# A change to a kernel

A Trainium2 kernel in raw Bass. Each change is traced through the code before it is run; then its result is given, and at the end why.

## The inputs

The reference program's inputs, by name, type and shape:

~~~text
x: float32 [8, 512, 512]
ctx_768: float32 [8, 512, 384]
L0_attn_ln_gamma: float32 [512]
L0_attn_ln_beta: float32 [512]
L0_attn_w_qkv: float32 [512, 3072]
L0_attn_w_out: float32 [1024, 512]
L0_attn_log_temp: float32 [1]
L0_xattn_Wq: float32 [512, 512]
L0_xattn_bq: float32 [512]
L0_xattn_Wk: float32 [384, 512]
L0_xattn_bk: float32 [512]
L0_xattn_Wv: float32 [384, 512]
L0_xattn_bv: float32 [512]
L0_xattn_Wo: float32 [512, 512]
L0_xattn_bo: float32 [512]
L0_ffn_W_fc: float32 [2048, 512]
L0_ffn_b_fc: float32 [2048]
L0_ffn_A_fc: float32 [16, 512]
L0_ffn_B_fc: float32 [2048, 16]
L0_ffn_W_proj: float32 [512, 2048]
L0_ffn_b_proj: float32 [512]
L0_ffn_A_proj: float32 [16, 2048]
L0_ffn_B_proj: float32 [512, 16]
~~~

## The kernel

This version passes the check below. Parts that the changes do not touch are left out, as marked.

~~~python
from contextlib import ExitStack
import numpy as np
import concourse.bass as bass
from concourse import mybir
P = 128
F32, BF16, F16 = mybir.dt.float32, mybir.dt.bfloat16, mybir.dt.float16
I8, I32 = mybir.dt.int8, mybir.dt.int32
ALU = mybir.AluOpType
ACT = mybir.ActivationFunctionType
AX = mybir.AxisListType
ABSMAX = bass.bass_isa.ReduceOp.absmax
NB, T, D = 8, 512, 512
NT, KC = T // P, D // P
H, DH = 16, 64
INNER = H * DH
PAIRS = INNER // P
QKV_UNITS = 2 * PAIRS + 2 * NT
DC, CC = 384, 384 // P
XD = 32
G = P // XD
# ... lines 21 to 23 left out
LN_EPS = 1e-5
CLAMP = 10000.0
# ... lines 26 to 32 stand in the diff
START_AT = tuple((0, 2, 4)[n % 3] for n in range(2 * LEAD))
CLIP_SPAN = 64.0
# ... lines 35 to 39 left out
class Chain:
    def __init__(self, eng, sem, per, at, base=0):
        self.eng, self.sem, self.per, self.at, self.n, self.base = eng, sem, per, at, 0, base
    def step(self, ins):
        self.n += 1
        ins.then_inc(self.sem, 1)
    def wait(self):
        self.eng.wait_ge(self.sem, self.at * self.per + self.base + self.n)
    def link(self, ins):
        self.step(ins)
        self.wait()
    def end(self):
        assert self.n == self.per, (self.n, self.per)
def decoder(nc, x, ctx_768, g_ln, b_ln, w_qkv, w_out, log_temp, Wq, bq, Wk, bk, Wv, bv, Wo, bo,
            W_fc, b_fc, A_fc, B_fc, W_proj, b_proj, A_proj, B_proj, out):
    tok = lambda a: a.rearrange("(t p) d -> p t d", p=P)
    col = lambda a: a.rearrange("(k p) -> p k", p=P)
    chunk = lambda a: a.rearrange("(k p) n -> p k n", p=P)
# ... lines 58 to 63 left out
    x1_scr = scratch("x1_scr", (NB, P, NT, D), F32)
    half_scr = [scratch(f"half{n}_scr", (NB * KC, P, T), F16) for n in range(4)]
    v_scr = scratch("v_scr", (NB * KC, P, NT, P), F32)
# ... lines 67 to 69 left out
    x2_scr = scratch("x2_scr", (NB, P, NT, D), F32)
    with ExitStack() as ctx:
        def sb(name, shape, dt):
# ... lines 73 to 79 stand in the diff
            def __init__(self, at=0):
                self.at = at
            def __call__(self, dt, *dims):
                size = {F32: 4, I32: 4, BF16: 2, F16: 2, I8: 1}[dt]
                n = int(np.prod(dims))
                words = (n * size + 3) // 4
                a = arena[:, self.at:self.at + words]
                self.at += words
                assert self.at <= ARENA, self.at
                if dt != F32:
                    a = a.bitcast(dt)
                a = a[:, 0:n]
                if len(dims) == 2:
                    return a.rearrange("p (a b) -> p a b", a=dims[0])
                if len(dims) == 3:
                    return a.rearrange("p (a b c) -> p a b c", a=dims[0], b=dims[1])
                if len(dims) == 4:
                    return a.rearrange("p (a b c d) -> p a b c d", a=dims[0], b=dims[1], c=dims[2])
                return a
        ident = sb("ident", [P, P], F32)
        identb = sb("identb", [P, P], BF16)
        identh = sb("identh", [P, P], F16)
# ... lines 102 to 104 left out
        scale = sb("scale", [P, 12], F32)
# ... lines 106 to 113 left out
        C_QKV, C_DOTS, C_O, C_Y, NEG_SD, C_OFF, C_FC, C_PROJ, B_FCS, B_PROJS, C_HW = range(11)
# ... lines 115 to 117 left out
        bet = sb("bet", [P, KC], F32)
# ... lines 119 to 134 left out
        dve_step = sem("dve_step")
# ... lines 136 to 138 left out
        def S(name):
            if name not in names:
                names[name] = sem(name)
            return names[name]
# ... lines 143 to 169 left out
            "rs_tile": H * NT,
            **{f"dq_stored{s}": 16 for s in range(4)},
        }
        def hold(e):
            e.sem_inc(S(f"held_{e.engine.name}"), 1)
# ... lines 175 to 177 left out
        def batches(e, body):
            with e.Fori(0, NB // 2) as j:
                body(j * 2, 0)
                body(j * 2 + 1, 1)
        def batches_peeled(e, body):
            for b in (0, 1):
                body(b, b)
            with e.Fori(1, NB // 2 - 1) as j:
                body(j * 2, 0)
                body(j * 2 + 1, 1)
            for b in (NB - 2, NB - 1):
                body(b, b % 2)
        def through(e, body):
            body(0, 0)
            with e.Fori(0, NB // 2 - 1) as j:
# ... lines 193 to 195 left out
        def is_batch(b, n):
            return isinstance(b, int) and b == n
        def ahead(e, load, store):
            load(0, 0)
            with e.Fori(0, NB // 2 - 1) as j:
# ... lines 201 to 206 left out
        cB = Carve()
        xB = cB(F32, 2, NT, D)
        hB = cB(F32, 2, KC, T)
        wqkv_f = cB(F32, KC, 3 * INNER)
# ... lines 211 to 226 stand in the diff
        hqC = cC(BF16, 2, KC, T)
        cD = Carve()
        hqD = cD(BF16, 2, KC, T)
        q8D = cD(I8, 8, T)
        qkvD = cD(BF16, 2, QKV_UNITS, T)
        cE = Carve()
        qE = cE(BF16, PAIRS, T)
        kE = cE(BF16, PAIRS, T)
        dq8 = cE(I8, 4, NT, T)
        ymax = cE(F32, 4, NT)
        m8 = cE(I8, 4, NT)
        negm_b = cE(F32, 2, H * NT)
        sum_b = cE(F32, 2, H * NT)
        e_dump = cE(BF16, 2 * NT, T)
        cF = Carve(max(cD.at, cE.at))
        floor_row = cF(F32, T)
        sum_back = cF(F32, NB * H * NT)
        log_sum = cF(F32, NB * H * NT)
        cG = Carve()
# ... lines 246 to 250 left out
        negm_g = cG(F32, 2, H * NT)
        KEPT = NB * PAIRS - PAIRS // 2
# ... lines 253 to 258 stand in the diff
                return oG_last[:, m, :] if m < PAIRS // 2 else oG[:, n - PAIRS // 2, :]
            return oG[:, n, :] if isinstance(n, int) else oG[:, bass.ds(n, 1), :].rearrange("p a t -> p (a t)")
        PT = [bank[:, 2 * s:2 * s + 2, :].rearrange("p a b -> p (a b)").bitcast(BF16)
              .rearrange("p (j i) -> p j i", j=NT) for s in (0, 1)]
        cH = Carve(NT * INNER)
# ... lines 264 to 266 left out
        cI = Carve(cH.at)
        Wq_s = cI(F32, KC, D)
        bq16 = cI(F32, KC)
        x1_odd = cI(F32, NT, D)
        y8 = cI(I8, NT, D)
        assert cI.at <= cG.at - KEPT * T
        x1_of = [Carve(at)(F32, NT, D) for at in (NT * INNER // 2, 0, NT * INNER, NT * INNER + NT * D)]
        x1_of[1] = x1_odd
        assert NT * INNER + 2 * NT * D <= cH.at
        cQ = Carve(cG.at - KEPT * T + NB * NT * D)
        x1T = cQ(F32, 2, KC, T)
        q32 = cQ(F32, KC, T)
        q_halves = cQ(F16, 2, 2, KC, T)
        cX = Carve()
        X_END = ARENA - 42 * 256
# ... lines 282 to 332 left out
        assert cW.at <= ARENA - 42 * 256
        cK = Carve(ARENA - 42 * 256)
        Wo_s = cK(F32, KC, D)
        bo_s = cK(F32, D)
        oK = cK(F32, 2, KC, T)
        xK = cK(F32, 2, NT, D)
# ... lines 339 to 342 left out
        def _(sp):
            with nc.allow_non_contiguous_dma(reason="one column of 512 numbers"):
                sp.dma_start(gam[:, :], col(g_ln)).then_inc(const_in, 16)
                sp.dma_start(bet[:, :], col(b_ln)).then_inc(const_in, 16)
            sp.dma_start(ltemp[:, :], log_temp.rearrange("(a b) -> a b", a=1).broadcast_to([P, 1])
# ... lines 348 to 350 left out
            def load_x(b):
                sp.dma_start(xB[:, b % 2], tok(x[b])).then_inc(S(f"x_in{b % 2}"), 16)
# ... lines 353 to 366 stand in the diff
                    sp.wait_ge(S("h8_done"), b - 1)
                sp.dma_start(hC[:, b % 2], h_scr[b]).then_inc(S(f"h_in{b % 2}"), 16)
# ... lines 369 to 371 left out
            for b in range(NB):
# ... lines 373 to 379 stand in the diff
                if b == NB - 1:
                    sp.wait_ge(S("z_turned"), NB * NT)
# ... lines 382 to 394 stand in the diff
                rows = lambda w, r: w.rearrange("(p a) d -> p (a d)", p=P)[:, KC * D * r:KC * D * (r + 1)]
# ... lines 396 to 406 left out
            def at4(scr, b):
# ... lines 408 to 416 stand in the diff
            def store_qkv(b, par):
# ... lines 418 to 423 left out
            def load_pair(b, p):
                sp.wait_ge(S("rs_tile"), (b * H + 2 * p + 2) * NT)
                src = at4(qkv_scr, b)
                sp.dma_start(qE[:, p, :], src[:, p, :]).then_inc(S(f"sc_in{p}"), 16)
                sp.dma_start(kE[:, p, :], src[:, PAIRS + p, :]).then_inc(S(f"sc_in{p}"), 16)
            def store_dq(b, h):
# ... lines 430 to 444 stand in the diff
            def load_dq(b, h):
# ... lines 446 to 457 left out
            def heads_dma(b, par):
                more = not is_batch(b, NB - 1)
# ... lines 460 to 472 left out
            sp.dma_start(Wq_s, chunk(Wq)).then_inc(S("wI_in"), 16)
            with nc.allow_non_contiguous_dma(reason="a column of 512 numbers"):
                sp.dma_start(bq16, col(bq)).then_inc(S("wI_in"), 16)
# ... lines 476 to 480 left out
            for b in range(NB):
                sp.wait_ge(S("x1_ready"), b + 1)
                sp.dma_start(x1_scr[b], x1_of[b % 4]).then_inc(S("x1_stored"), 16)
                sp.wait_ge(S("split_done"), (NB + b) * KC + KC)
# ... lines 485 to 505 left out
            def load_v(i, par):
# ... lines 507 to 509 left out
                sp.dma_start(vX[:, par], at4(v_scr, i)).then_inc(S(f"vX_in{par}"), 16)
# ... lines 511 to 531 left out
            def load_rec(i, par):
                sp.wait_ge(S("rec_stored"), i * 16 + 16)
                hold(sp)
                for g in range(G):
                    row = rec_scr[i, g:g + 1, :] if isinstance(i, int) else rec_scr[bass.ds(i, 1), g, :]
                    sp.dma_start(recB[XD * g:XD * g + XD, par, :], row.broadcast_to([XD, T])).then_inc(S(f"rec_in{par}"), 16)
# ... lines 538 to 564 left out
            sp.dma_start(bnat_f, chunk(B_fc)).then_inc(S("ranks_in"), 16)
            sp.dma_start(bnat_p, chunk(B_proj)).then_inc(S("ranks_in"), 16)
# ... lines 567 to 572 left out
            sp.dma_start(Wo_s, chunk(Wo)).then_inc(S("wI_in"), 16)
            sp.dma_start(bo_s, bo.rearrange("(a n) -> a n", a=1).broadcast_to([P, D])).then_inc(S("wI_in"), 16)
# ... lines 575 to 594 left out
            with nc.allow_non_contiguous_dma(reason="a column of 2048 numbers"):
                sp.dma_start(bf_s[:, :], col(b_fc)).then_inc(const_in, 16)
            sp.dma_start(bp_s, b_proj.rearrange("(a n) -> a n", a=1).broadcast_to([P, D])).then_inc(const_in, 16)
# ... lines 598 to 624 left out
        def _(pool):
# ... lines 626 to 628 left out
            for m in (ident, identb, identh):
# ... lines 630 to 635 left out
            for name, n in START.items():
                pool.sem_inc(S(name), n)
# ... lines 638 to 650 left out
            batches(pool, widen)
# ... lines 652 to 657 stand in the diff
            barrier(pool, 7)
# ... lines 659 to 667 left out
            with pool.Fori(0, GROUPS // 4 - 1) as j:
# ... lines 669 to 674 left out
        def _(pe):
            mm = nc.tensor.matmul
            pe.wait_ge(const_made, 7)
            def turn_z(b):
                if b:
                    pe.wait_ge(S("h_ready"), b * KC)
                for t in range(NT):
                    pe.wait_ge(S("z_ready"), b * NT + t + 1)
# ... lines 683 to 727 stand in the diff
                        last = mm(dst, wqkv_q[:, k, P * u:P * u + P], hq[:, k, :],
                                  start=k == 0, stop=k == KC - 1)
                    else:
                        t, n = (u - 2 * PAIRS) // 2, (u - 2 * PAIRS) % 2
                        c0 = 2 * INNER + 512 * n
                        last = mm(dst, hq[:, k, P * t:P * t + P], wqkv_q[:, k, c0:c0 + 512],
# ... lines 734 to 743 left out
            batches(pe, qkv_size)
# ... lines 745 to 753 left out
            def size_scores(b, par, p, t):
# ... lines 755 to 758 left out
                for n in (0, 1):
                    r = slice(DH * n, DH * n + DH)
                    last = mm(bank[:, 4 + 2 * (t % 2) + n, :], qkvD[r, par, p, P * t:P * t + P],
# ... lines 762 to 771 left out
            with pe.Fori(0, NB // 2 - 1) as j:
# ... lines 773 to 778 left out
            barrier(pe, 5)
# ... lines 780 to 793 stand in the diff
                pe.wait_ge(S("aTG_done"), b * H + s + 1)
# ... lines 795 to 799 left out
            def values_of_head(b, par, h):
# ... lines 801 to 805 left out
                for j in range(NT):
                    last = mm(bank[r:r + DH, 4 + (h // 2) % 4, :], vG[:, par, j, DH * (h % H):DH * (h % H) + DH],
# ... lines 808 to 833 left out
            pe.wait_ge(S("wI_in"), 16 * 6)
# ... lines 835 to 902 left out
            def group(i, r):
                for c in range(NT):
                    scores = not (isinstance(i, int) and i * G + c + LEAD >= NB * H)
# ... lines 906 to 938 left out
            pe.wait_ge(S("wI_in"), 16 * 8)
# ... lines 940 to 1027 left out
            def hidden(b, par, s):
# ... lines 1029 to 1037 left out
                mm(dst, Bt_f[:, P * s:P * s + P], tS[:, par, :], start=False, stop=True).then_inc(S("fc_mm"), 1)
# ... lines 1039 to 1053 left out
            def ffn(b, par):
# ... lines 1055 to 1066 left out
                mm(bank[:, 6, :], group_sum[:, :], u32, start=True, stop=True).then_inc(S("proj_mm"), 1)
# ... lines 1068 to 1070 left out
                for t in range(NT):
                    mm(bank[:, t, :], uS[:, P * t:P * t + P], Bt_p, start=False, stop=True).then_inc(S("out_mm"), 1)
# ... lines 1073 to 1077 left out
            batches_peeled(pe, ffn)
            barrier(pe, 13)
        @block.scalar
        def _(act):
            A = nc.scalar.activation
            for par in (0, 1):
                act.wait_ge(S(f"x_in{par}"), 16)
            for k in range(KC):
                act.dma_start(wqkv_f[:, k, :], chunk(w_qkv)[:, k, :]).then_inc(S("wA_in"), 16)
            act.dma_start(wout_f, chunk(w_out)).then_inc(S("wA_in"), 16)
            def h_out(b):
                act.wait_ge(S("z_turned"), b * NT + NT)
                if b >= 2:
                    act.wait_ge(S(f"h_stored{b % 2}"), 16 * (b // 2))
                    act.wait_ge(S("h_peak"), b - 1)
                for k in range(KC):
# ... lines 1094 to 1126 stand in the diff
                    act.wait_ge(S("qkv_mm"), b * DUOS + DUOS + d + 1)
                    act.wait_ge(S("qkv_conv"), b * DUOS + d + 1)
                    A(q8D[:, 2 * (d % 4):2 * (d % 4) + 2, :], bank[:, 2 * (d % 2):2 * (d % 2) + 2, :], ACT.Identity,
                      bias=floor_c[:, :], scale=fac[:, C_QKV:C_QKV + 1]).then_inc(S("qkv_evac"), 1)
            batches(act, qkv_out)
# ... lines 1132 to 1137 stand in the diff
                    act.wait_ge(S("negm_ready"), b * H + h + 1)
                    for t in range(NT):
                        c = NT * h + t
# ... lines 1141 to 1147 stand in the diff
            A(sum_back, log_sum, ACT.Exp, scale=-1.0).then_inc(S("log_done"), 1)
            barrier(act, 6)
            def pair_out(b, p):
                act.wait_ge(S("pvG_mm"), b * H + 16 + 2 * p + 2)
                A(pair_of_o(b * PAIRS + p), bank[:, 4 + p % 4, :], ACT.Copy).then_inc(S("oG_evac"), 1)
            def weigh(b, par):
                for s in range(H):
# ... lines 1155 to 1158 left out
                    for t in range(NT):
                        c = NT * s + t
                        A(eG[:, s % 2, t, :], dqG[:, s % 4, t, :], ACT.Exp, bias=negm_g[:, par, c:c + 1],
                          scale=exp_scale).then_inc(S("eG_done"), 1)
                    if s % 2 and not (is_batch(b, 0) and s < 5):
# ... lines 1164 to 1168 left out
            for b in range(NB):
                for t in range(NT):
                    act.wait_ge(S("y_mm"), b * NT + t + 1)
                    A(y_of[b][:, t, :], bank[:, 4 * (b % 2) + t, :], ACT.Copy).then_inc(S("y_evac"), 1)
            barrier(act, 8)
            act.wait_ge(S("b16_ready"), 2)
            def x1_turned_out(b):
                for k in range(KC):
                    act.wait_ge(S("x1_turned"), b * KC + k + 1)
                    if k == 0 and b >= 2:
                        act.wait_ge(S("q_mm"), (b - 1) * KC)
                    A(x1T[:, b % 2, k, :], bank[:, k, :], ACT.Copy).then_inc(S("x1T_done"), 1)
            def queries_out(b):
                for o in range(KC):
                    act.wait_ge(S("q_mm"), b * KC + o + 1)
                    if b:
                        act.wait_ge(S("split_done"), (NB + b - 1) * KC + o + 1)
                    A(q32[:, o, :], bank[:, 4 + o, :], ACT.Identity, bias=bq16[:, o:o + 1], scale=HALF
# ... lines 1187 to 1193 left out
            def sums_out(i, par):
# ... lines 1195 to 1197 left out
                A(sumS[:, par], bank[:, 7, :], ACT.Copy).then_inc(S("sumS_done"), 1)
            def values_out(i, r):
# ... lines 1200 to 1202 left out
                A(oX[:, r, :], bank[:, 6, :], ACT.Copy).then_inc(S("oX_evac"), 1)
            def max_turned(i, par):
                act.wait_ge(S("nmT_mm"), i + 1)
                A(nmT[:, par, :], turned_max, ACT.Copy).then_inc(S("nmT_ready"), 1)
            def group(i, r):
                for c in range(NT):
# ... lines 1209 to 1214 left out
                    for a in (0, 1):
                        act.wait_ge(S("sT_mm"), i * 8 + 2 * c + a + 1)
                        A(eT[:, r % 2, 2 * a:2 * a + 2, c, :], bank[:, 2 + 2 * a:4 + 2 * a, :], ACT.Exp,
                          scale=XSCALE / HALF ** 2).then_inc(S("eX_done"), 1)
# ... lines 1219 to 1232 left out
            def quantise_weight(n, k):
                for q in range(4):
                    act.wait_ge(S(f"wJ_in{q}"), 16 * n + 16)
                    r = slice(QW * q, QW * q + QW)
                    A(wn8[:, r], wn[:, r], ACT.Identity, scale=inv[:, k:k + 1]).then_inc(S("w8_done"), 1)
            def widen_weight(dst):
                for q in range(4):
                    r = slice(QW * q, QW * q + QW)
                    A(dst[:, r], wn8[:, r], ACT.Copy).then_inc(S("wnh_ready"), 1)
# ... lines 1242 to 1266 left out
            def x2_turned_out(b, k):
# ... lines 1268 to 1271 left out
                A(x2T[:, k, :], bank[:, 7, :], ACT.Copy, scale=HALF).then_inc(S("x2T_done"), 1)
            def hidden(b, par):
                for f in range(FC):
# ... lines 1275 to 1278 left out
                    A(gel[:, f % 4, :], bank[:, 4 + f % 2, :], ACT.Gelu, bias=bf_s[:, f:f + 1],
                      scale=fac[:, C_FC:C_FC + 1]).then_inc(S("gel_done"), 1)
# ... lines 1281 to 1283 left out
            for k in range(KC):
                act.wait_ge(S("x2_turned"), k + 1)
                A(x2T[:, k, :], bank[:, 5 + (42 + k) % 3, :], ACT.Copy, scale=HALF).then_inc(S("x2T_done"), 1)
# ... lines 1287 to 1289 left out
        def _(dve):
            V = nc.vector
            one = [0]
            def link(ins):
                one[0] += 1
                ins.then_inc(dve_step, 1)
                dve.wait_ge(dve_step, one[0])
# ... lines 1297 to 1310 left out
            def reduced(n):
                dve.sem_inc(peak_ready, 1)
# ... lines 1313 to 1323 left out
            dve.sem_inc(peak_ready, 1)
# ... lines 1325 to 1345 left out
            def norm_factors(ch):
# ... lines 1347 to 1354 left out
                ch.link(V.tensor_scalar(rstd[:, :].bitcast(I32), newton[:, :].bitcast(I32), -1.0, float(0x5F3759DF),
                                        ALU.mult, ALU.add))
                for _ in range(3):
                    ch.link(V.tensor_tensor(newton[:, :], rstd[:, :], rstd[:, :], ALU.mult))
                    ch.link(V.scalar_tensor_tensor(newton[:, :], newton[:, :], -0.5, var_eps[:, :], ALU.mult, ALU.mult))
                    ch.link(V.scalar_tensor_tensor(rstd[:, :], newton[:, :], 1.5, rstd[:, :], ALU.add, ALU.mult))
# ... lines 1361 to 1363 left out
            def normed(dst, src, t):
                return V.tensor_scalar(dst, src, mv[:, t, 0:1], rstd[:, t:t + 1], ALU.subtract, ALU.mult)
            def first_norm(b):
                ch = Chain(dve, S("norm_step"), NORM, b)
# ... lines 1368 to 1371 left out
                ch.end()
            def gamma_beta():
                dve.wait_ge(apeak_ready, 1)
                power_of_two(S_GAMMA, S_BETA + 1)
                for n, (v, k) in enumerate(((gam, S_GAMMA), (bet, S_BETA))):
# ... lines 1377 to 1384 stand in the diff
            def weight_peaks():
# ... lines 1386 to 1388 left out
                dve.sem_inc(peak_ready, 1)
# ... lines 1390 to 1393 left out
                link(V.tensor_scalar(w8[:, 0:3 * INNER], wqkv_f[:, k, :], iv(S_WQKV), None, ALU.mult))
                link(V.tensor_copy(wqkv_q[:, k, :], w8[:, 0:3 * INNER]))
# ... lines 1396 to 1421 stand in the diff
                    weight_scales()
                if b in (3, 4):
                    quantise_wqkv(2 * b - 6)
# ... lines 1425 to 1431 stand in the diff
            reduced(3)
# ... lines 1433 to 1435 left out
            def quantise_h(b, par):
                dve.wait_ge(S(f"h_in{par}"), b * 8 + 16 - 8 * par)
                V.tensor_scalar(h8C, hC[:, par].rearrange("p a b -> p (a b)"), iv(S_H), FLOOR, ALU.mult, ALU.add
# ... lines 1439 to 1441 left out
                V.tensor_copy(hqC[:, par].rearrange("p a b -> p (a b)"), h8C).then_inc(S("hq_ready"), 1)
# ... lines 1443 to 1450 stand in the diff
                    s = 2 * (u % 4)
# ... lines 1452 to 1456 left out
                    if u == QH // 2 and not is_batch(b, NB - 1):
                        quantise_h(b + 1, 1 - par)
            batches_peeled(dve, size_qkv)
# ... lines 1460 to 1466 left out
            with dve.Fori(0, NB) as b:
# ... lines 1468 to 1482 left out
            link(V.memset(floor_row, FLOOR))
            link(V.tensor_scalar(floor_row, floor_row, fac[:, C_OFF:C_OFF + 1], None, ALU.mult))
# ... lines 1485 to 1490 left out
            def pair_max(b, par, p, step):
                s = 2 * p % 4
                m_pair = m8[:, s:s + 2, :].rearrange("p a b -> p (a b)")
                if step == 0:
                    dve.wait_ge(S("dq_done"), b * (H * NT) + 8 + NT * (2 * p + 2))
                    V.tensor_copy(m_pair, ymax[:, s:s + 2, :].rearrange("p a b -> p (a b)")).then_inc(S("m_ready"), 1)
                else:
# ... lines 1498 to 1503 stand in the diff
                    dve.wait_ge(S(f"dq_stored{s}"), b * 64 + 16 * (h // 4) + 16)
                    dve.wait_ge(S("sum_done"), b * H + h + 1)
# ... lines 1506 to 1512 stand in the diff
                            if h:
# ... lines 1514 to 1521 stand in the diff
            through(dve, quantise)
# ... lines 1523 to 1526 left out
            link(V.tensor_scalar(scale[:, both], apeak[:, both], 1.0 / 127, None, ALU.mult))
            link(V.tensor_scalar(fac[:, C_FC:C_PROJ + 1], scale[:, both], 1.0 / HALF, None, ALU.mult))
            link(V.reciprocal(inv[:, both], scale[:, both]))
# ... lines 1530 to 1538 left out
            link(V.scalar_tensor_tensor(log_sum, sum_back, -1.0, log_sum, ALU.add, ALU.add))
            link(V.tensor_tensor(neg_m[:, :], neg_m[:, :], log_sum, ALU.subtract))
# ... lines 1541 to 1552 left out
            def floor_weights(b, par):
                for s in range(H):
# ... lines 1555 to 1559 left out
                    V.tensor_scalar(aG[:, s % 2].rearrange("p t j -> p (t j)"), eG[:, s % 2].rearrange("p t j -> p (t j)"),
                                    iv(S_ATTN), 128.5 + 2.0 ** -16, ALU.mult, ALU.add).then_inc(S("aG_done"), NT)
# ... lines 1562 to 1612 left out
            dve.wait_ge(S("wI_in"), 16 * 6)
            V.tensor_scalar(bq16, bq16, HALF, None, ALU.mult).then_inc(S("b16_ready"), 1)
# ... lines 1615 to 1625 left out
            def split_queries(b):
# ... lines 1627 to 1629 left out
                for o in range(KC):
                    dve.wait_ge(S("q_evac"), b * KC + o + 1)
                    ch.link(V.tensor_copy(q_halves[:, b % 2, 0, o, :], q32[:, o, :]))
                    V.tensor_tensor(q_halves[:, b % 2, 1, o, :], q32[:, o, :], q_halves[:, b % 2, 0, o, :], ALU.subtract
                                    ).then_inc(S("split_done"), 1)
# ... lines 1635 to 1651 left out
            def max_pair(h, mp, hs, u, at=0):
                dve.wait_ge(S("sX_mm"), h * 2 + u + 1)
                V.tensor_reduce(mxX[:, mp, hs, 2 * u:2 * u + 2], bank[:, at:at + 2, :], AX.X, ALU.max).then_inc(S("sX_red"), 1)
            def split_max(i, mp, first, second):
# ... lines 1656 to 1666 left out
                if second:
                    ch.link(V.tensor_tensor(by_tile(restX), by_tile(negX), slots[:, :, :, 0], ALU.subtract))
                    ch.link(V.tensor_copy(slots[:, :, :, 1], by_tile(restX)))
                    V.tensor_tensor(slots[:, :, :, 2], by_tile(restX), slots[:, :, :, 1], ALU.subtract).then_inc(S("nm_ready"), 1)
# ... lines 1671 to 1728 left out
            dve.wait_ge(S("wI_in"), 16 * 8)
# ... lines 1730 to 1755 left out
            def halves_of_a(n):
# ... lines 1757 to 1761 left out
                V.scalar_tensor_tensor(low(dst), low(src), HALF, low(dst), ALU.mult, ALU.subtract).then_inc(S("w_moved_dve"), 1)
            def halves_of_b():
                dve.wait_ge(S("w_moved_act"), 5)
                for r in (1, 3):
                    q = slice(32 * r, 32 * r + 32)
                    V.tensor_tensor(Bt_f[q, :], bfull_f[q, :], Bt_f[q, :], ALU.subtract).then_inc(S("w_moved_dve"), 1)
                    V.tensor_tensor(Bt_p[q, :], bfull_p[q, :], Bt_p[q, :], ALU.subtract).then_inc(S("w_moved_dve"), 1)
# ... lines 1769 to 1778 left out
            def split_x2(ch, b, par, k):
                dve.wait_ge(S("x2T_done"), b * KC + k + 1)
                ch.link(V.tensor_copy(xh[:, par, k, :], x2T[:, k, :]))
                V.tensor_tensor(xl[:, par, k, :], x2T[:, k, :], xh[:, par, k, :], ALU.subtract).then_inc(S("xl_done"), 1)
            def split_ranks(ch, b, par):
                dve.wait_ge(S("rank_mm"), b + 2)
                ch.link(V.tensor_scalar(tS[:, par, :], bank[:, 7, :], 1.0 / HALF, None, ALU.mult))
                V.scalar_tensor_tensor(tS[64:P, par, :], bank[64:P, 7, :], 1.0 / HALF, tS[64:P, par, :], ALU.mult,
                                       ALU.subtract).then_inc(S("tS_ready"), 1)
# ... lines 1788 to 1797 left out
            def split_hidden(ch, b, f):
                dve.wait_ge(S("gel_done"), b * FC + 2 + f + 1)
                ch.link(V.tensor_scalar(gh[:, f % 8, :], gel[:, f % 4, :], HALF, None, ALU.mult))
                V.scalar_tensor_tensor(gl[:, f % 8, :], gel[:, f % 4, :], HALF, gh[:, f % 8, :], ALU.mult,
                                       ALU.subtract).then_inc(S("gl_done"), 1)
            def split(b, par):
# ... lines 1804 to 1824 left out
                V.scalar_tensor_tensor(uS[64:P, :], bank[64:P, 6, :], 1.0 / HALF, uS[64:P, :], ALU.mult,
                                       ALU.subtract).then_inc(S("uS_ready"), 1)
                for t in range(NT):
                    dve.wait_ge(S("out_mm"), b * NT + t + 1)
                    V.scalar_tensor_tensor(x2[:, par, t, :], bank[:, t, :], fac[:, C_PROJ:C_PROJ + 1], x2[:, par, t, :],
                                           ALU.mult, ALU.add).then_inc(S("out_evac"), 1)
# ... lines 1831 to 1862 left out
~~~

## The check

Each version is built for the chip and then run in the instruction-level simulator with its race detector on. The run must end, and the outputs must be finite and agree with the reference within bounds. A version can fail by a data race, a semaphore race, a deadlock, NaN or inf, wrong values, a read of memory that it has not written, or a refusal by the build. The simulator fills memory that was never written with NaN and refuses most reads of bytes that still belong to an earlier tile. The race detector takes semaphore waits and drains, with what follows from them, as order. Queue order serves between TensorE's matmuls and transposes, except in the row-tile case below; on another engine it does not order a compute instruction's write after an earlier compute instruction's read, whatever the distance. It also counts as data races, when nothing orders them, two engines on one PSUM bank and 32-partition quadrant, reads included; two matmuls from different row tiles of one tiling mode into one bank and quadrant; and two Pool instructions in which different Q7 cores both read or both write the same 16 partitions, the cores being counted from each operand's start partition. A wait on an engine's compute instruction covers its earlier compute instructions. Most reads of SBUF or PSUM bytes last written under another tensor's name are refused, padding included.

## Change 1, to the kernel above

~~~diff
--- before.py
+++ after.py
@@ -26,7 +26,6 @@
 XSCALE = float(XD) ** -0.5
 HALF = 16.0
 DUOS = QKV_UNITS // 2
-UNITS_K = CC + NT + KC
 NEXT_AT = (7, 9, 11, 13)
 GROUPS = NB * H // G
 LEAD = 5
@@ -73,7 +72,7 @@
             return ctx.enter_context(nc.sbuf_tensor(name, shape, dt))
         def sem(name):
             return ctx.enter_context(nc.semaphore(name))
-        ARENA = 190 * 1024 // 4
+        ARENA = 196 * 1024 // 4
         arena = sb("arena", [P, ARENA], F32)
         bank = ctx.enter_context(nc.psum_tensor("bank", [P, 8, 512], F32))
         class Carve:
@@ -211,16 +210,10 @@
         wout_f = cB(F32, PAIRS, D)
         w_parts = Carve(cB.at - KC * 3 * INNER - PAIRS * D)(F32, NB, KC * D)
         w8 = cB(I8, 4096)
-        Wk_s = cB(F32, CC, D)
-        Wv_s = cB(F32, CC, D)
-        bk16 = cB(F32, KC)
-        bv_s = cB(F32, D)
         cx = cB(F32, 2, NT, DC)
-        cxT = cB(F32, CC, T)
-        t32 = cB(F32, KC, T)
-        k_halves = cB(F16, 2, KC, T)
-        vI = cB(F32, NT, D)
-        assert cB.at <= ARENA - (24 + 8) * 256
+        KEEP_AT = ARENA - (24 + 8) * 256 - NB * CC * T
+        assert cB.at <= KEEP_AT
+        cxT = Carve(KEEP_AT)(F32, NB * CC, T)
         cC = Carve()
         hC = cC(F32, 2, KC, T)
         h8C = cC(I8, KC * T)
@@ -253,6 +246,15 @@
         oG = cG(F32, KEPT, T)
         oG_last = vG[:, 0].rearrange("p t n -> p (t n)").bitcast(F32).rearrange("p (a t) -> p a t", t=T)
         assert cG.at <= ARENA - 8 * 256
+        c6 = Carve(max(cD.at, cE.at, cF.at))
+        Wk_s = c6(F32, CC, D)
+        Wv_s = c6(F32, CC, D)
+        bk16 = c6(F32, KC)
+        bv_s = c6(F32, D)
+        t32 = c6(F32, KC, T)
+        k_halves = c6(F16, 2, KC, T)
+        vI = c6(F32, NT, D)
+        assert c6.at <= KEEP_AT
         def pair_of_o(n):
             if isinstance(n, int) and n >= NB * PAIRS - PAIRS:
                 m = n - (NB * PAIRS - PAIRS)
@@ -353,14 +355,8 @@
             def load_ctx(b):
                 sp.dma_start(cx[:, b % 2], tok(ctx_768[b])).then_inc(S(f"c_in{b % 2}"), 16)
             load_ctx(0)
-            sp.dma_start(Wv_s, chunk(Wv)).then_inc(S("wI_in"), 16)
             load_x(0)
             load_x(1)
-            sp.wait_ge(S("wI_in"), 16)
-            sp.dma_start(Wk_s, chunk(Wk)).then_inc(S("wI_in"), 16)
-            with nc.allow_non_contiguous_dma(reason="a column of 512 numbers"):
-                sp.dma_start(bk16, col(bk)).then_inc(S("wI_in"), 16)
-            sp.dma_start(bv_s, bv.rearrange("(a n) -> a n", a=1).broadcast_to([P, D])).then_inc(S("wI_in"), 16)
             load_ctx(1)
             def load_h(b):
                 if b >= 2:
@@ -373,7 +369,7 @@
                 if b + 2 < NB:
                     sp.wait_ge(S("z_turned"), b * NT + NT)
                     load_x(b + 2)
-                    sp.wait_ge(S("kv_mm"), b * UNITS_K + CC)
+                    sp.wait_ge(S("kv_mm"), b * CC + CC)
                     load_ctx(b + 2)
                 sp.wait_ge(S("h_ready"), b * KC + KC)
                 sp.dma_start(h_scr[b], hB[:, b % 2]).then_inc(S(f"h_stored{b % 2}"), 16)
@@ -382,13 +378,6 @@
                     for n in (0, 1):
                         sp.wait_ge(S(f"h_stored{n}"), 16)
                         load_h(n)
-                sp.wait_ge(S("v_ready"), b * NT + NT)
-                for o in range(KC):
-                    sp.dma_start(v_scr[b * KC + o], vI[:, :, P * o:P * o + P]).then_inc(S("v_stored"), 16)
-                sp.wait_ge(S("split_done"), b * KC + KC)
-                for n in (0, 1):
-                    sp.dma_start(half_scr[2 + n][b * KC:b * KC + KC].rearrange("o p t -> p o t"), k_halves[:, n]
-                                 ).then_inc(S("k_stored"), 16)
             for n in (0, 1):
                 sp.wait_ge(S(f"h_stored{n}"), 16 * NB // 2)
             def load_part(n):
@@ -408,9 +397,12 @@
                 return scr[b] if isinstance(b, int) else scr[bass.ds(b, 1)].rearrange("a p k t -> p (a k) t")
             sp.wait_ge(S("hq_stored0"), 16 + 16 * NB // 2)
             sp.wait_ge(S("hq_stored1"), 16 + 16 * NB // 2)
-            sp.wait_ge(S("v_stored"), 64 * NB)
-            sp.wait_ge(S("k_stored"), 32 * NB)
             barrier(sp, 3)
+            sp.dma_start(Wv_s, chunk(Wv)).then_inc(S("wI_in"), 16)
+            sp.dma_start(Wk_s, chunk(Wk)).then_inc(S("wI_in"), 16)
+            with nc.allow_non_contiguous_dma(reason="a column of 512 numbers"):
+                sp.dma_start(bk16, col(bk)).then_inc(S("wI_in"), 16)
+            sp.dma_start(bv_s, bv.rearrange("(a n) -> a n", a=1).broadcast_to([P, D])).then_inc(S("wI_in"), 16)
             def load_hq(b, par):
                 sp.wait_ge(S("qkv_mm"), b * DUOS + 1)
                 sp.dma_start(hqD[:, par], at4(hq_scr, b)).then_inc(S(f"h_in{par}"), 16)
@@ -430,15 +422,29 @@
                 sp.wait_ge(S("dq_done"), b * (H * NT) + 8 + 4 * h + 4)
                 dst = dq_scr[b * H + h] if isinstance(b, int) else dq_scr[bass.ds(b * H + h, 1)].rearrange("a p t j -> p (a t) j")
                 sp.dma_start(dst, dq8[:, h % 4]).then_inc(S(f"dq_stored{h % 4}"), 16)
+            def store_v(b):
+                sp.wait_ge(S("v_ready"), b * NT + NT)
+                for o in range(KC):
+                    sp.dma_start(v_scr[b * KC + o], vI[:, :, P * o:P * o + P]).then_inc(S("v_stored"), 16)
+            def store_k(b):
+                sp.wait_ge(S("split_done"), b * KC + KC)
+                for n in (0, 1):
+                    sp.dma_start(half_scr[2 + n][b * KC:b * KC + KC].rearrange("o p t -> p o t"), k_halves[:, n]
+                                 ).then_inc(S("k_stored"), 16)
             for p in range(PAIRS):
                 load_pair(0, p)
-            with sp.Fori(0, NB - 1) as b:
+            for b in range(NB):
                 for p in range(PAIRS):
                     store_dq(b, 2 * p)
                     store_dq(b, 2 * p + 1)
-                    load_pair(b + 1, p)
-            for h in range(H):
-                store_dq(NB - 1, h)
+                    if b + 1 < NB:
+                        load_pair(b + 1, p)
+                    if p == 2 and b:
+                        store_k(b - 1)
+                store_v(b)
+            store_k(NB - 1)
+            sp.wait_ge(S("v_stored"), 64 * NB)
+            sp.wait_ge(S("k_stored"), 32 * NB)
             for s in range(4):
                 sp.wait_ge(S(f"dq_stored{s}"), 16 + 16 * NB * H // 4)
             barrier(sp, 6)
@@ -652,6 +658,18 @@
             over_partitions(5, S_DOTS, S_DOTS + 1)
             barrier(pool, 5)
             over_partitions(6, S_WFC, S_WPROJ + 1)
+            def split_keys(b):
+                ch = Chain(pool, S("split_step"), KC, b)
+                for o in range(KC):
+                    pool.wait_ge(S("kv_evac"), NB * CC + b * KC + o + 1)
+                    if o == 0 and not is_batch(b, 0):
+                        pool.wait_ge(S("k_stored"), b * 32)
+                    ch.link(nc.gpsimd.tensor_copy(k_halves[:, 0, o, :], t32[:, o, :]))
+                    nc.gpsimd.tensor_tensor(k_halves[:, 1, o, :], t32[:, o, :], k_halves[:, 0, o, :], ALU.subtract
+                                            ).then_inc(S("split_done"), 1)
+                ch.end()
+            for b in range(NB):
+                split_keys(b)
             over_partitions(7, S_ATTN, S_ATTN + 1)
             barrier(pool, 6)
             over_partitions(8, S_O, S_O + 1)
@@ -683,45 +701,20 @@
                     for k in range(KC):
                         last = nc.tensor.transpose(bank[:, k, P * t:P * t + P], xB[:, b % 2, t, P * k:P * k + P], ident[:, :])
                     last.then_inc(S("z_turned"), 1)
-            def kv_bank(b, n):
-                before = b * UNITS_K + n - 4 if n >= 4 else (b - 1) * UNITS_K + (UNITS_K - 3 + n if n < 3 else UNITS_K - 4)
-                if before >= 0:
-                    pe.wait_ge(S("kv_evac"), before + 1)
-                return bank[:, 4 + n % 4, :]
             def turn_ctx(b):
                 pe.wait_ge(S(f"c_in{b % 2}"), 16 * (b // 2) + 16)
                 for k in range(CC):
-                    dst = kv_bank(b, k)
+                    n = b * CC + k
+                    if n >= 4:
+                        pe.wait_ge(S("kv_evac"), n - 3)
                     for t in range(NT):
-                        last = nc.tensor.transpose(dst[:, P * t:P * t + P], cx[:, b % 2, t, P * k:P * k + P], ident[:, :])
+                        last = nc.tensor.transpose(bank[:, 4 + n % 4, P * t:P * t + P], cx[:, b % 2, t, P * k:P * k + P], ident[:, :])
                     last.then_inc(S("kv_mm"), 1)
-            def ctx_values(b):
-                for t in range(NT):
-                    dst = kv_bank(b, CC + t)
-                    if t == 0:
-                        pe.wait_ge(S("kv_evac"), b * UNITS_K + CC)
-                    for k in range(CC):
-                        last = mm(dst, cxT[:, k, P * t:P * t + P], Wv_s[:, k, :], start=k == 0, stop=k == CC - 1)
-                    last.then_inc(S("kv_mm"), 1)
-            def ctx_keys(b):
-                for o in range(KC):
-                    dst = kv_bank(b, CC + NT + o)
-                    for k in range(CC):
-                        last = mm(dst, Wk_s[:, k, P * o:P * o + P], cxT[:, k, :], start=k == 0, stop=k == CC - 1)
-                    last.then_inc(S("kv_mm"), 1)
-            turn_ctx(0)
-            pe.wait_ge(S("wI_in"), 16)
-            ctx_values(0)
-            turn_z(0)
-            pe.wait_ge(S("wI_in"), 16 * 4)
-            ctx_keys(0)
-            for b in range(1, NB):
+            for b in range(NB):
                 turn_ctx(b)
                 turn_z(b)
-                ctx_values(b)
-                ctx_keys(b)
             pe.wait_ge(S("h_ready"), NB * KC)
-            pe.wait_ge(S("kv_evac"), NB * UNITS_K)
+            pe.wait_ge(S("kv_evac"), NB * CC)
             def qkv_unit(hq, dst, u):
                 for k in range(KC):
                     if u < 2 * PAIRS:
@@ -780,14 +773,31 @@
             def scores(h, t, dst):
                 r = slice(DH * (h % 2), DH * (h % 2) + DH)
                 return mm(dst, qE[r, h // 2, P * t:P * t + P], kE[r, h // 2, :], start=True, stop=True)
-            with pe.Fori(0, NB) as b:
+            def kv_step(b, p, k):
+                t = p // 2
+                if p % 2 == 0:
+                    dst = bank[:, 4 + t % 2, :]
+                    if k == 0 and b * NT + t >= 2:
+                        pe.wait_ge(S("v_ready"), b * NT + t - 1)
+                    last = mm(dst, cxT[:, b * CC + k, P * t:P * t + P], Wv_s[:, k, :], start=k == 0, stop=k == CC - 1)
+                else:
+                    dst = bank[:, 6 + t % 2, :]
+                    if k == 0 and b * KC + t >= 2:
+                        pe.wait_ge(S("kv_evac"), NB * CC + b * KC + t - 1)
+                    last = mm(dst, Wk_s[:, k, P * t:P * t + P], cxT[:, b * CC + k, :], start=k == 0, stop=k == CC - 1)
+                if k == CC - 1:
+                    last.then_inc(S("kv_mm"), 1)
+            pe.wait_ge(S("wI_in"), 16 * 4)
+            for b in range(NB):
                 for h in range(H):
                     if h % 2 == 0:
                         pe.wait_ge(S(f"sc_in{h // 2}"), b * 32 + 32)
                     for t in range(NT):
-                        pe.wait_ge(S("dq_done"), b * (H * NT) + NT * h + t + 1)
-                        last = scores(h, t, bank[:, 4 * (h % 2) + t, :])
-                        last.then_inc(S("rs_tile"), 1)
+                        pe.wait_ge(S("dq_done"), b * (H * NT) + NT * h + t + 1 + 4)
+                        scores(h, t, bank[:, t, :]).then_inc(S("rs_tile"), 1)
+                        n = NT * (h % 2) + t
+                        if n in (1, 4, 7):
+                            kv_step(b, h // 2, n // 3)
             barrier(pe, 6)
             def weights_turned(b, s):
                 pe.wait_ge(S("aG_done"), b * (H * NT) + 8 + NT * s + NT)
@@ -1094,33 +1104,12 @@
                     A(hB[:, b % 2, k, :], bank[:, k, :], ACT.Identity, bias=bet[:, k:k + 1], scale=gam[:, k:k + 1]
                       ).then_inc(S("h_ready"), 1)
             def ctx_turned_out(b):
-                for n in range(CC):
-                    act.wait_ge(S("kv_mm"), b * UNITS_K + n + 1)
+                for n in range(b * CC, b * CC + CC):
+                    act.wait_ge(S("kv_mm"), n + 1)
                     A(cxT[:, n, :], bank[:, 4 + n % 4, :], ACT.Copy).then_inc(S("kv_evac"), 1)
-            def values_kept(b):
-                for n in range(CC, CC + NT):
-                    act.wait_ge(S("kv_mm"), b * UNITS_K + n + 1)
-                    if n == CC and b:
-                        act.wait_ge(S("v_stored"), 64 * b)
-                    A(vI[:, n - CC, :], bank[:, 4 + n % 4, :], ACT.Copy).then_inc(S("kv_evac"), 1)
-            def keys_kept(b):
-                for o in range(KC):
-                    n = CC + NT + o
-                    act.wait_ge(S("kv_mm"), b * UNITS_K + n + 1)
-                    if b:
-                        act.wait_ge(S("split_done"), (b - 1) * KC + o + 1)
-                    A(t32[:, o, :], bank[:, 4 + n % 4, :], ACT.Identity, bias=bk16[:, o:o + 1], scale=HALF
-                      ).then_inc(S("kv_evac"), 1)
-            ctx_turned_out(0)
-            values_kept(0)
-            act.wait_ge(S("b16_ready"), 1)
-            h_out(0)
-            keys_kept(0)
-            for b in range(1, NB):
+            for b in range(NB):
                 ctx_turned_out(b)
                 h_out(b)
-                values_kept(b)
-                keys_kept(b)
             barrier(act, 3)
             def qkv_out(b, par):
                 for d in range(DUOS):
@@ -1132,6 +1121,12 @@
             barrier(act, 5)
             exp_scale = nc.scalar.alloc_register("exp_scale")
             nc.scalar.load(exp_scale, scale[0:1, S_DOTS:S_DOTS + 1].bitcast(I32))
+            def keys_kept(b, o):
+                act.wait_ge(S("kv_mm"), NB * CC + b * PAIRS + 2 * o + 2)
+                if not is_batch(b, 0):
+                    act.wait_ge(S("split_done"), b * KC + o + 1 - KC)
+                A(t32[:, o, :], bank[:, 6 + o % 2, :], ACT.Identity, bias=bk16[:, o:o + 1], scale=HALF
+                  ).then_inc(S("kv_evac"), 1)
             def sums(b, par):
                 for h in range(H):
                     act.wait_ge(S("sum_done"), b * H + 4 + h - 1)
@@ -1141,7 +1136,10 @@
                         last = A(e_dump[:, NT * (h % 2) + t, :], dq8[:, h % 4, t, :], ACT.Exp, bias=negm_b[:, par, c:c + 1],
                                  scale=exp_scale, accum_out=sum_b[:, par, c:c + 1])
                     last.then_inc(S("sum_done"), 1)
-            batches(act, sums)
+                    if h % 4 == 3:
+                        keys_kept(b, h // 4)
+            act.wait_ge(S("b16_ready"), 1)
+            batches_peeled(act, sums)
             act.wait_ge(S("rows_kept"), NB)
             A(log_sum, row_sum[:, :], ACT.Ln).then_inc(S("log_done"), 1)
             act.wait_ge(S("log_done"), 1)
@@ -1377,8 +1375,6 @@
                     g8 = gam8[:, KC * n:KC * n + KC]
                     link(V.tensor_scalar(g8, v[:, :], iv(k), None, ALU.mult))
                     link(V.tensor_scalar(v[:, :], g8, sc(k), None, ALU.mult))
-                dve.wait_ge(S("wI_in"), 16 * 4)
-                V.tensor_scalar(bk16, bk16, HALF, None, ALU.mult).then_inc(S("b16_ready"), 1)
             def h_peak(b):
                 dve.wait_ge(S("h_ready"), b * KC + KC)
                 amax(stats[:, b:b + 1], hB[:, b % 2], AX.XY).then_inc(S("h_peak"), 1)
@@ -1396,26 +1392,11 @@
             def quantise_wout():
                 link(V.tensor_scalar(w8[:, :], wout_f.rearrange("p a b -> p (a b)"), iv(S_WOUT), None, ALU.mult))
                 link(V.tensor_copy(wout_q.rearrange("p a b -> p (a b)"), w8[:, :]))
-            def bias_values(b):
-                for t in range(NT):
-                    dve.wait_ge(S("kv_evac"), b * UNITS_K + CC + t + 1)
-                    V.tensor_tensor(vI[:, t, :], vI[:, t, :], bv_s, ALU.add).then_inc(S("v_ready"), 1)
-            def split_keys(b):
-                ch = Chain(dve, S("split_step"), KC, b)
-                if b:
-                    dve.wait_ge(S("k_stored"), 32 * b)
-                for o in range(KC):
-                    dve.wait_ge(S("kv_evac"), b * UNITS_K + CC + NT + o + 1)
-                    ch.link(V.tensor_copy(k_halves[:, 0, o, :], t32[:, o, :]))
-                    V.tensor_tensor(k_halves[:, 1, o, :], t32[:, o, :], k_halves[:, 0, o, :], ALU.subtract
-                                    ).then_inc(S("split_done"), 1)
-                ch.end()
             first_norm(0)
             gamma_beta()
             for b in range(NB - 1):
                 h_peak(b)
                 first_norm(b + 1)
-                bias_values(b)
                 if b == 2:
                     weight_peaks()
                 if b == 3:
@@ -1425,7 +1406,6 @@
                     quantise_wqkv(2 * b - 5)
                 if b == 5:
                     quantise_wout()
-                split_keys(b)
             h_peak(NB - 1)
             dve.wait_ge(S("h_peak"), NB)
             link(amax(peak[:, S_H:S_H + 1], stats[:, 0:NB]))
@@ -1443,8 +1423,6 @@
             for n in (0, 1):
                 dve.wait_ge(S(f"h_stored{n}"), 16 * NB // 2)
             quantise_h(0, 0)
-            bias_values(NB - 1)
-            split_keys(NB - 1)
             def size_qkv(b, par):
                 for u in range(QH):
                     dve.wait_ge(S("qkv_sized"), b * QH + u + 1)
@@ -1498,6 +1476,11 @@
                     dve.wait_ge(S("m_ready"), b * PAIRS + p + 1)
                     V.tensor_scalar(negm_b[:, par, 2 * NT * p:2 * NT * (p + 1)], m_pair, fac[:, NEG_SD:NEG_SD + 1], None,
                                     ALU.mult).then_inc(S("negm_ready"), 2)
+            def values_kept(b, t):
+                dve.wait_ge(S("kv_mm"), NB * CC + b * PAIRS + 2 * t + 1)
+                if t == 0 and not is_batch(b, 0):
+                    dve.wait_ge(S("v_stored"), b * 64)
+                V.tensor_tensor(vI[:, t, :], bank[:, 4 + t % 2, :], bv_s, ALU.add).then_inc(S("v_ready"), 1)
             def quantise(b, par):
                 for h in range(H):
                     s = h % 4
@@ -1506,7 +1489,7 @@
                     for t in range(NT):
                         dve.wait_ge(S("rs_tile"), b * (H * NT) + H * NT + NT * h + t + 1)
                         hold(dve)
-                        V.tensor_tensor_reduce(dq8[:, s, t, :], bank[:, 4 * (h % 2) + t, :], floor_row,
+                        V.tensor_tensor_reduce(dq8[:, s, t, :], bank[:, t, :], floor_row,
                                                fac[:, C_DOTS:C_DOTS + 1], -3.0e38, ALU.add, ALU.max,
                                                accum_out=ymax[:, s, t:t + 1]).then_inc(S("dq_done"), 1)
                         if h % 2 == 0 and t in (0, 1) and not (is_batch(b, 0) and h == 0):
@@ -1514,8 +1497,12 @@
                                 pair_max(b, par, h // 2 - 1, t)
                             else:
                                 pair_max(b - 1, 1 - par, PAIRS - 1, t)
+                        if h % 4 == 3 and t == 0:
+                            values_kept(b, h // 4)
                     if h == 5 and not is_batch(b, 0):
                         keep_rows(b - 1, 1 - par)
+            dve.wait_ge(S("wI_in"), 16 * 4)
+            V.tensor_scalar(bk16, bk16, HALF, None, ALU.mult).then_inc(S("b16_ready"), 1)
             dve.wait_ge(S("part_sized"), NB)
             link(amax(peak[:, S_WFC:S_WPROJ + 1], w_peak[:, :].rearrange("p (w n) -> p w n", w=2)))
             dve.sem_inc(peak_ready, 1)
~~~

### Trace

1. Hunks in order.
   - Constants: `UNITS_K` goes and the arena grows to 196 KiB (50176 words).
   - Carving: the key and value buffers leave `cB` for a new `c6`. `cxT` becomes 24 slices at `KEEP_AT`.
   - SP: the `wI_in` loads move after barrier 3, `load_ctx` waits on a new count, and `store_v`/`store_k` move into the score phase, which is now unrolled.
   - Pool gains `split_keys`.
   - PE: of the context work, the first phase keeps only the turning. The score phase uses banks 0-3 and `kv_step` uses banks 4-7.
   - ACT: `values_kept`, `keys_kept` and the `b16_ready` wait leave the first phase. `keys_kept` joins `sums`.
   - DVE: the `bk16` scaling leaves `gamma_beta`, `bias_values` and `split_keys` go, and `values_kept` joins `quantise`.

2. Space in words.
   - `cB`: 4096+4096+12288+4096+1024+3072 = 28672. `KEEP_AT` = 50176-8192-12288 = 29696, so the assert holds. `cxT` ends at 41984, exactly 32*256 below the top.
   - `cD` = 2048+1024+12288 = 15360. `cE` = 2048*4+16+4+256 = 8468. `cF` ends at 16896.
   - `c6` adds 1536+1536+4+512+2048+2048+2048 = 9732 and ends at 26628, under 29696.
   - The other SBUF tensors are partly left out, so no total against 208 KiB can be formed.

3. Does loading `Wv_s` at 18432 after barrier 3 hit `w_parts` (8192 to 24576)? The lines that load and size the parts are left out. `qkvD` covers 3072 to 15360 and already reuses part of that range in the next phase. The printed lines show no fault here.

4. First-phase context counts. `turn_ctx` unit n=4 (b=1, k=1) waits for `kv_evac` at 1, which is unit 0 leaving bank 4. Unit 23 waits for 20, which is unit 19, also bank 7. ACT waits for `kv_mm` at n+1 and writes `cxT[:, n]`. SP's `load_ctx(b + 2)` waits for `b * CC + CC`, the last read of that `cx` half. PE ends with `kv_evac` at 24, which also orders its later reads of `cxT`.

5. Which orders left with the removed first-phase waits? The old ACT sequence had
   `act.wait_ge(S("b16_ready"), 1)` directly before `h_out(0)`. The old increment was the last instruction of `gamma_beta`, after
   `link(V.tensor_scalar(v[:, :], g8, sc(k), None, ALU.mult))`
   for v = `gam` and then `bet`. So that wait put both rewrites of `gam` and `bet` before ACT's first use. Now the increment comes much later on DVE, and ACT waits for it only before `batches_peeled(act, sums)`.

6. Does another wait give `h_out(0)` that order? Its instruction is
   `A(hB[:, b % 2, k, :], bank[:, k, :], ACT.Identity, bias=bet[:, k:k + 1], scale=gam[:, k:k + 1])`.
   For b=0 its only wait is `z_turned` at 4, since the `b >= 2` waits are skipped. Earlier ACT waits are `x_in0`, `x_in1` at 16 and `kv_mm` at 1, 2, 3.
   - `kv_mm` up to 3 needs only `c_in0` and the identity setup.
   - `z_turned` at 4 needs `turn_z(0)`, which skips its `h_ready` wait and takes `z_ready` at 1 to 4.
   - DVE runs `first_norm(0)` and then `gamma_beta()`. The printed `gamma_beta` raises no `z_ready`. Batch 0's four counts therefore belong to work ahead of it, or DVE would itself come too late for them.

   `gamma_beta` also waits for `apeak_ready`, a Pool result, before it writes. Nothing from DVE after those writes reaches ACT before `h_out(0)`.

7. Is it a conflict whichever engine is quicker? ACT reads `gam[:, 0:1]` and `bet[:, 0:1]`, and DVE writes all four columns of both. Neither side waits for the other: `gamma_beta` takes no `h_ready`, and the first DVE wait on `h_ready` is in `h_peak(0)`, after it. The Trainium skill says engines run independently and synchronise only through semaphores. The pair is unordered on every schedule. If ACT comes first, batch 0 also uses unquantised gamma and beta, so wrong values stand behind the race. For b=1, DVE's `first_norm(1)` follows `gamma_beta`, so only batch 0 is exposed.

8. Scores in banks 0-3. Tile m = 64b+4h+t now waits for `dq_done` at m+5. With the start of 8 implied by the store counts, m=4 waits for 9, tile 0 having left bank 0, and m=511 waits for 516, tile 507. Even and odd heads use different 64-row tiles in one bank. DVE's read waits for `rs_tile`, and PE's next write waits for that read, so the two row tiles are ordered.

9. `kv_step` runs at n = 1, 4, 7, giving k = 0, 1, 2. Pair p=0 ends at head 1; `values_kept(b, 0)` waits for 24+8b+1 at head 3. Pair 7 ends at head 15; `keys_kept(b, 3)` waits for 24+8b+8. Bank 4 or 5 is reused after `v_ready` counts the value two before, and bank 6 or 7 after `kv_evac` counts the key two before. The interleaved scores are in other banks, so no open group is cleared.

10. Could the stores deadlock?
    - `store_k(b - 1)` after pair 2 of batch b needs key 3 of batch b-1. ACT evacuates that key after head 15's sums, which need the pair maximum that DVE makes at head 0 of batch b. SP reaches the store later, so that holds.
    - Pool's first split of batch b waits for `k_stored` at 32b, while ACT's evacuations wait only for batch b-1's splits.
    - `values_kept(b, 0)` at head 3 waits for 64b, and `store_v(b - 1)` needs only batch b-1 work plus score tiles of that batch.

    No cycle appears.

11. New Pool work uses SBUF operands only. `ch.link` waits between the copy and the subtraction. `split_step` and `split_done` reach 32 before barrier 6, ahead of the DVE query splits. DVE's value add has one PSUM input, and `bv_s` is covered by `wI_in` at 64.

12. Weighing: the space, banks, counts and store order hold on the printed lines. The removed `b16_ready` wait was the only order between `gamma_beta` and `h_out(0)`. The forecast is a data race on `gam` and `bet` between DVE's writes and ACT's reads in batch 0, met early in the run. Wrong values would be the secondary effect.

Verdict before the run: it fails with a data race (chance of passing: 4 in 100).

### Result

The version failed with a data race.

~~~text
RaceCondition: Single-core race (core 0)
READ(bet) without proper synchronization with prior op WRITE(bet) which is DVE instruction #60, but this READ is only synchronized with DVE instructions through #48.
Prior Instruction I-15500 : DVE TensorScalarPtr wait:S[dve_step]>=35 out=[dt.float32@bet_set:[[4, 128], [1, 4]]] in=[dt.int8@gam8_set+4:[[8, 128], [1, 4]], dt.float32@scale_set+1:[[12, 128], [1, 1]]] op0=AluOpType.mult reverse0=False op1=AluOpType.bypass reverse1=False apply_transpose=False is_tensor_scalar_addr=False is_scalar_tensor_tensor=False is_tensor_tensor_scan=False negate_second_output=False  update:S[dve_step]++1
Current Instruction I-12349 : ACT Activation wait:S[z_turned]>=4 out=[dt.float32@arena_set+4096:[[50176, 128], [1, 512]]] in=[dt.float32@bank_set:[[4096, 128], [1, 512]], dt.float32@bet_set:[[4, 128], [1, 1]], dt.float32@gam_set:[[4, 128], [1, 1]], 0] func=ActivationFunctionType.Identity  update:S[h_ready]++1
~~~

## Trying a fix

Steps 5 to 7 found this. DVE #60, which waits for `dve_step` at 35, writes `bet`; ACT's `h_out(0)` read waits for `z_turned` at 4 and is ordered only through #48. `gamma_beta` has to raise `b16_ready` again, with its later counts moved up by one.

~~~diff
--- before.py
+++ after.py
@@ -1110,4 +1110,6 @@
             for b in range(NB):
                 ctx_turned_out(b)
+                if b == 0:
+                    act.wait_ge(S("b16_ready"), 1)
                 h_out(b)
             barrier(act, 3)
@@ -1139,5 +1141,5 @@
                     if h % 4 == 3:
                         keys_kept(b, h // 4)
-            act.wait_ge(S("b16_ready"), 1)
+            act.wait_ge(S("b16_ready"), 2)
             batches_peeled(act, sums)
             act.wait_ge(S("rows_kept"), NB)
@@ -1170,5 +1172,5 @@
                     A(y_of[b][:, t, :], bank[:, 4 * (b % 2) + t, :], ACT.Copy).then_inc(S("y_evac"), 1)
             barrier(act, 8)
-            act.wait_ge(S("b16_ready"), 2)
+            act.wait_ge(S("b16_ready"), 3)
             def x1_turned_out(b):
                 for k in range(KC):
@@ -1376,4 +1378,5 @@
                     link(V.tensor_scalar(g8, v[:, :], iv(k), None, ALU.mult))
                     link(V.tensor_scalar(v[:, :], g8, sc(k), None, ALU.mult))
+                dve.sem_inc(S("b16_ready"), 1)
             def h_peak(b):
                 dve.wait_ge(S("h_ready"), b * KC + KC)
~~~

Each `link` waits for its write, so `b16_ready` reaches 1 only after `gam` and `bet` are rewritten, 2 with `bk16` and 3 with `bq16`, and the three ACT waits match. No semaphore is added. All increments come from DVE in order, so a later one cannot race an earlier wait. The risks are a left-out user of `b16_ready` and a second fault that the race hid, such as `c6` over `w_parts`. Passing is more likely than not. Chance of passing: 77 in 100.

The patched version passed the check.

The pass confirms that the signal from `gamma_beta` orders both rewrites before `h_out(0)`, and that the raised counts fit; the patched version was not run on a chip. The patch cures the fault and keeps every part of the change. It gives up only ACT's freedom to start `h_out(0)` before the rewrites, which the kernel before the change did not have either.

## Why change 1 failed

The Trainium skill's architecture page gives the rule: engines run in parallel and are ordered only through semaphores. Before the change, the `b16_ready` increment closed `gamma_beta`, so a wait named for `bk16` also covered `gam` and `bet`. A chip would be harmed too, since ACT may read `gam` and `bet` before or during the rewrite.

The trace in hindsight. Steps 5 to 7 decided it and hold. Step 6 rested on left-out lines for where `z_ready` is raised, and the message agrees with its inference. Step 3 left the loads of the parts open and step 2 the full SBUF total. The patched version's pass settles both for the build and the simulator, along with the counts and store order of steps 8 to 10. The wrong values named as a second effect were not seen by themselves, since the run ended at the race; the patched version orders that pair.

To carry over. When a change moves or removes a semaphore wait or its increment, list the earlier reads and writes on the signalling engine that the wait also covered. For each one that conflicts with a later access on the waiting engine, find another chain of waits that orders the two.
